# A change to a kernel

A Trainium2 kernel in raw Bass. Each change is traced through the code before it is run; then its result is given, and at the end why.

## The inputs

The reference program's inputs, by name, type and shape:

~~~text
L0_attn_x: float32 [8, 512, 128]
L0_attn_Wq: float32 [128, 128]
L0_attn_bq: float32 [128]
L0_attn_Wk: float32 [128, 128]
L0_attn_bk: float32 [128]
L0_attn_Wv: float32 [128, 128]
L0_attn_bv: float32 [128]
L0_attn_temperature: float32 [16, 1, 1]
L0_ffn_wqkv: float32 [2, 128, 1536]
L0_ffn_q_scale: float32 [2, 64]
L0_ffn_k_scale: float32 [2, 64]
L0_ffn_wo: float32 [2, 512, 128]
L0_ffn_ln_g: float32 [2, 128]
L0_ffn_ln_b: float32 [2, 128]
L0_ffn_w1: float32 [2, 128, 682]
L0_ffn_b1: float32 [2, 682]
L0_ffn_w2: float32 [2, 341, 128]
L0_ffn_b2: float32 [2, 128]
L0_c: float32 [8, 128]
L0_wmod: float32 [128, 768]
~~~

## The kernel

This version passes the check below. Parts that the changes do not touch are left out, as marked.

~~~python
from contextlib import ExitStack
import numpy as np
import concourse.bass as bass
from concourse import mybir
F32 = mybir.dt.float32
F32R = mybir.dt.float32r
BF16 = mybir.dt.bfloat16
ALU = mybir.AluOpType
ACT = mybir.ActivationFunctionType
AX = mybir.AxisListType
P = 128
B, T, D = 8, 512, 128
J = T // P
HA, DA = 16, 8
HQ = 4
L = 2
H, DH, W = 8, 64, 64
INNER = H * DH
PAIRS = H // 2
# ... lines 20 to 31 left out
STEPS = 2 * NG
SLOTS = 3
SLOT_USES = [len(range(k, STEPS, SLOTS)) for k in range(SLOTS)]
E_RING = 4
QZ_SLOTS = 2
LEAD = 2
WEIGH_LAG, VALUE_LAG = 2, 3
RESIDUAL_AT = (2 * NG - 1 + VALUE_LAG) - STEPS + 1
PREP = ["xT", "qT", "k", "v"]
PREP_AT = {"var": 1, "rsqrt": 2, "normal": 4, "xT": 6, "hT": 8, "qT": 9, "queries": 11, "k": 11, "v": 15}
SPLIT_AT = {"k": 13, "v": 17}
STREAMS = 2
B_BANKS = 4
NU = H
PT_LAG, AV_LAG = 2, 3
PR_SLOTS = 4
# ... lines 48 to 62 stand in the diff
            if 0 <= n - PT_LAG < NU:
                out.append(("pT", l, n - PT_LAG))
            if n >= AV_LAG and (n - AV_LAG) % 2:
                out.append(("av", l, (n - AV_LAG) // 2))
        out += [("wo", l), ("tok", l), ("lnT", l)]
        out += [(name, l, c) for name in ("gate", "up") for c in range(3)] + [("w2", l)]
    return out + [("yT",)]
B_USES = bank_uses()
# ... lines 71 to 77 stand in the diff
def merge_m(eng, sem, streams, order):
    for c in order:
        next(streams["xy".index(c)])
        eng.sem_inc(sem, 1)
def last_pass(engine):
    left = BODY[engine].count("x") - HEAD[engine]
    out = ""
    for c in BODY[engine]:
        if c == "y" or left > 0:
            out += c
            left -= c == "x"
    return out
def build(nc, x, wmod, wqkv1, wqkv, wo, w1, w2, cols_in, rows_in_, rotary, out):
    with ExitStack() as ctx:
        def tensor_in(stack, name, shape, dt=F32):
            return stack.enter_context(nc.sbuf_tensor(name, shape, dt))
# ... lines 94 to 97 left out
        def sems(name, n=STREAMS):
            return [sem(f"{name}{s}") for s in range(n)]
# ... lines 100 to 102 left out
        wo_sb = sb("wo_sb", [P, L, PAIRS, D])
# ... lines 104 to 111 left out
        rows = sb("rows", [P, 2 * D + 2 * L * DH])
        bk_bc, bv_bc = rows[:, 0:D], rows[:, D:2 * D]
        scale_bc = rows[:, 2 * D:].rearrange("p (w l d) -> p l w d", w=2, l=L)
        rot = sb("rot", [P, L, J, 2, 2, DH])
# ... lines 116 to 122 left out
        with ExitStack() as a_ctx:
# ... lines 124 to 127 left out
            qT = sa("qT", [D, 2, J, P])
# ... lines 129 to 142 left out
        def each(name, shape, dt=F32):
            return [sb(f"{name}{s}", shape, dt) for s in range(STREAMS)]
        stats1, mv1 = each("stats1_", [P, J, 6]), each("mv1_", [P, J, 2])
        var1, logs1, rstd1, tmp1 = (each(n, [P, J]) for n in ("var1_", "logs1_", "rstd1_", "tmp1_"))
        stats2, mv2 = each("stats2_", [P, J, 6]), each("mv2_", [P, J, 2])
        var2, logs2, rstd02, tmp2 = (each(n, [P, J]) for n in ("var2_", "logs2_", "rstd02_", "tmp2_"))
        y = each("y", [D, T])
        hs = each("hs", [D, T])
        rot_work = each("rot_work", [P, 4, INNER])
        xn2 = [r[:, 0].rearrange("p (j f) -> p j f", j=J) for r in rot_work]
        sq, sinp = [r[:, 0:2] for r in rot_work], [r[:, 2:4] for r in rot_work]
        pr = [r[:, 0:PR_SLOTS].rearrange("p s (w n) -> p s w n", w=4) for r in rot_work]
        work = each("work", [P, 2 * J * INNER])
        qk = [w[:, :].rearrange("p (i w n) -> p i w n", i=J, w=2) for w in work]
        v_al = each("v_al", [P, J, INNER])
        v_sh = [w[:, J * INNER:].rearrange("p (i n) -> p i n", i=J) for w in work]
        oT = [w[:, 0:PAIRS * T].rearrange("p (c t) -> p c t", c=PAIRS) for w in work]
        hn = [w[:, 0:T].rearrange("p (i n) -> p i n", i=J) for w in work]
        h2T = [w[:, T:2 * T] for w in work]
        gel = [[w[:, n * T:(n + 1) * T] for n in (2, 3, 0)] for w in work]
        up = [[w[:, (4 + n) * T:(5 + n) * T] for n in range(3)] for w in work]
# ... lines 164 to 170 stand in the diff
        banks = []
        with ExitStack() as p_ctx:
            for n in range(SLOTS):
                slots.append(p_ctx.enter_context(nc.psum_tensor(f"slot{n}", [P, 2, 512], F32)))
            PREP_BANK = p_ctx.enter_context(nc.psum_tensor("prep_bank", [P, 512], F32))
            O_BANK = p_ctx.enter_context(nc.psum_tensor("o_bank", [P, 512], F32))
        for n in range(STREAMS * B_BANKS):
            banks.append(ctx.enter_context(nc.psum_tensor(f"bank{n}", [P, 512], F32)))
        k_scr = nc.dram_tensor("k_scr", (HQ, HQ, 4, DA, T), F32)
        v_scr = nc.dram_tensor("v_scr", (HQ, HQ, 4, DA, T), F32)
        s_c, s_first, s_w, s_rot = sem("s_c"), sem("s_first"), sem("s_w"), sem("s_rot")
        s_ident, s_mask = sem("s_ident"), sem("s_mask")
        s_mask_done, s_mask_both = sem("s_mask_done"), sem("s_mask_both")
        s_silexp, s_sil, s_mod, s_setup = sem("s_silexp"), sem("s_sil"), sem("s_mod"), sem("s_setup")
        s_gates, s_gated = sem("s_gates"), sem("s_gated")
        s_chain = sem("s_chain")
        marker_sem = sem("marker")
        x_first, x_loaded = sem("x_first"), sem("x_loaded")
        a_full, a_free = sems("a_full", SLOTS), sems("a_free", SLOTS)
# ... lines 190 to 195 left out
        parts_ready, parts_out = sem("parts_ready"), sem("parts_out")
        v_in, k_in = sem("v_in"), sems("k_in", HQ)
        k_zero = sem("k_zero")
        max_ready = sem("max_ready")
        rz_ready, qz_ready = sem("rz_ready"), sem("qz_ready")
        av_done = sem("av_done")
        o_read = sem("o_read")
        x2_ready = sem("x2_ready")
        b_full = [sems(f"b_full{s}_", B_BANKS) for s in range(STREAMS)]
        b_free = [sems(f"b_free{s}_", B_BANKS) for s in range(STREAMS)]
        b_chain = sems("b_chain")
        x2_var, x2_log, x2_rstd = sems("x2_var"), sems("x2_log"), sems("x2_rstd")
        b_var, b_log, b_rstd = sems("b_var"), sems("b_log"), sems("b_rstd")
        xn2_ready = sems("xn2_ready")
        hs_low, hs_up = sems("hs_low"), sems("hs_up")
        sq_ready = sems("sq_ready")
# ... lines 212 to 221 stand in the diff
        stored = sems("stored")
        credited = (a_free + a_free + b_free[0] + b_free[1] + rot_sum + ss_ready + stored
                    + [p_free, parts_out, v_in, av_done, o_read] + k_in)
        def passed(eng, s, n):
            eng.wait_ge(s, n + 1)
        def a_take(pe, b, n, half):
            use = b * SLOT_USES[n % SLOTS] + n // SLOTS
            pe.wait_ge(a_free[n % SLOTS], 2 * use + 1 + half)
            return slots[n % SLOTS][:, half]
        def a_see(eng, b, n):
            eng.wait_ge(a_full[n % SLOTS], b * SLOT_USES[n % SLOTS] + n // SLOTS + 1)
            return slots[n % SLOTS], a_free[n % SLOTS]
        def a_done(eng, b, n):
            use = b * SLOT_USES[n % SLOTS] + n // SLOTS
            eng.wait_ge(a_free[n % SLOTS], 2 * use + 4)
        def p_take(pe, b, step):
            passed(pe, p_free, b * len(PREP) + PREP.index(step))
# ... lines 239 to 242 left out
        def p_done(eng, b, step):
            passed(eng, p_free, b * len(PREP) + PREP.index(step) + 1)
        def b_at(step):
            return B_USE[step] % B_BANKS, B_USE[step] // B_BANKS
        def b_take(pe, s, k, step, *read):
# ... lines 248 to 252 left out
            for mm, nn in need.items():
                passed(pe, b_free[s][mm], k * B_PER[mm] + nn)
            return banks[B_BANKS * s + m], b_full[s][m]
        def b_see(eng, s, k, step):
            m, n = b_at(step)
            eng.wait_ge(b_full[s][m], k * B_PER[m] + n + 1)
            return banks[B_BANKS * s + m], b_free[s][m]
        def b_done(eng, s, k, *steps):
            need = {}
            for step in steps:
                m, n = b_at(step)
                need[m] = max(need.get(m, 0), n + 1)
            for m, n in need.items():
                passed(eng, b_free[s][m], k * B_PER[m] + n)
# ... lines 267 to 270 left out
        def y_done(eng, s, k, l, half):
            if half:
                b_done(eng, s, k, ("wo", l))
            elif l:
                b_done(eng, s, k, ("w2", l - 1))
            else:
                b_done(eng, s, k, ("x2T",))
# ... lines 278 to 282 left out
        def _(sp):
            def load(dst, src, s=s_w):
                sp.dma_start(dst, src).then_inc(s, 16)
            def a_load(b, s):
                sp.dma_start(x_sb[:, b], x[b].rearrange("(p j) f -> p j f", j=J)).then_inc(s, 16)
            def a_parts(b, par):
                passed(sp, v_in, b * 16)
                for hh in range(HQ):
                    passed(sp, k_in[hh], b * 16)
                for n, (scr, parts) in enumerate(((k_scr, (hi, hi, lo, lo)), (v_scr, (hi, lo, hi, lo)))):
                    sp.wait_ge(parts_ready, b * 2 + n + 1)
                    for t, part in enumerate(parts):
                        sp.dma_start(scr[:, :, t].rearrange("q h d s -> (q h) d s"),
                                     part[:, n].rearrange("p j f -> p (j f)").bitcast(F32)).then_inc(parts_out, 16)
                passed(sp, parts_out, b * 16 * 8 + 16 * 8)
                sp.dma_start(v_rows[:, par].bitcast(F32),
                             v_scr[:].rearrange("q h t d s -> (h t d) q s")).then_inc(v_in, 16)
                for hh in range(HQ):
                    if not (isinstance(b, int) and b == 0):
                        sp.wait_ge(max_ready, b * STEPS - STEPS + (hh + 1) * (STEPS // HQ))
# ... lines 303 to 309 stand in the diff
                sp.wait_ge(out_ready[s], k + 1)
                sp.dma_start(out[2 * k + s].rearrange("(p j) f -> p j f", j=J), gated[s]).then_inc(stored[s], 16)
            now = [0] * STREAMS
            def b_stream(s):
                while True:
                    for l in range(L):
                        b_shift_v(s, now[s], l)
                        yield
                    b_store(s, now[s])
                    now[s] = now[s] + 1
                    yield
            load(cols[:], cols_in, s_c)
            load(wmod_sb, wmod, s_c)
            a_load(0, x_first)
            load(rows[:], rows_in_.partition_broadcast(P), s_first)
            load(wqkv1_sb[:], wqkv1, s_first)
# ... lines 326 to 329 left out
            sp.wait_ge(k_zero, 1)
# ... lines 331 to 335 left out
            sp.wait_ge(s_mask_done, 1)
# ... lines 337 to 341 left out
            a_over(sp)
            sp.sem_inc(marker_sem, 1)
            streams = [b_stream(s) for s in range(STREAMS)]
            merge_m(sp, marker_sem, streams, "x" * HEAD["SP"])
            for k in range(B // STREAMS - 1):
                now[:] = [k, k]
                merge_m(sp, marker_sem, streams, BODY["SP"])
            now[:] = [B // STREAMS - 1] * STREAMS
            merge_m(sp, marker_sem, streams, last_pass("SP"))
            for s in range(STREAMS):
                passed(sp, stored[s], 16 * (B // STREAMS))
        @block.gpsimd
        def _(pool):
# ... lines 355 to 367 left out
            pool.wait_ge(s_mask, 3)
            pool.memset(mask[0:W, 0:W], MASKED).then_inc(s_mask_done, 1)
            pool.memset(k_rows[:].bitcast(F32), 0.0).then_inc(k_zero, 1)
            def a_weigh(b, par, g):
                hh, j = GROUPS[g]
                pool.wait_ge(rz_ready, b * NG + g + 1)
                if g == 0:
                    pool.wait_ge(q_copied, b + 1)
                if j >= QZ_SLOTS:
                    passed(pool, av_done, b * NG + g - QZ_SLOTS + 1)
                pool.tensor_tensor(qz[:, hh, j % QZ_SLOTS, :, DA * hh:DA * hh + DA],
                                   qT[:, par, j, :].rearrange("p (q h d) -> p q h d", q=HQ, h=HQ)[:, :, hh, :],
                                   rz[:, g % E_RING, :].unsqueeze(2).broadcast_to([P, HQ, DA]),
                                   ALU.mult).then_inc(qz_ready, 1)
            def b_rotary(s, k, l, n):
                i, w = ROTATIONS[n]
# ... lines 384 to 396 stand in the diff
                                   rz2[s][:, u, :].unsqueeze(2).broadcast_to([P, 4, 2 * W]),
                                   ALU.mult).then_inc(pr_ready[s], 1)
            now = [0] * STREAMS
            def b_stream(s):
                while True:
                    for l in range(L):
                        for n in range(2 * J):
# ... lines 404 to 411 stand in the diff
                                now[s] = now[s] + 1
                            yield
            def a_batch(b, par):
                for g in range(NG):
                    a_weigh(b, par, g)
            a_batch(0, 0)
            for i in range((B - 2) // 2):
                a_batch(2 * i + 1, 1)
                a_batch(2 * i + 2, 0)
            a_batch(B - 1, 1)
            a_over(pool)
            pool.sem_inc(marker_sem, 1)
            streams = [b_stream(s) for s in range(STREAMS)]
            merge_m(pool, marker_sem, streams, "x" * HEAD["POOL"])
            for k in range(B // STREAMS - 1):
                now[:] = [k, k]
                merge_m(pool, marker_sem, streams, BODY["POOL"])
            now[:] = [B // STREAMS - 1] * STREAMS
            merge_m(pool, marker_sem, streams, last_pass("POOL"))
        @block.scalar
        def _(act):
            act.preload_act_table_set(EXP_LN)
            act.wait_ge(s_c, 32)
            act.activation(cT[:, 0, :], c_col, ACT.Exp, scale=-1.0).then_inc(s_silexp, 1)
            def a_rsqrt(b):
# ... lines 437 to 439 left out
                act.activation(rstd0[:], logs[:], ACT.Exp, scale=-0.5).then_inc(a_rstd, 1)
            def a_modulate(b):
                stand(act)
                bank = p_see(act, b, "xT")
                act.activation(hT[:], bank[:].rearrange("p (j n) -> p j n", j=J), ACT.Identity,
                               scale=mod_col[:, b, 0:1], bias=mod_col[:, b, 1:2]).then_inc(p_free, 1)
            def a_queries(b, par):
                bank = p_see(act, b, "qT")
                act.activation(qT[:, par], bank[:].rearrange("p (j n) -> p j n", j=J), ACT.Identity,
                               bias=bq_col).then_inc(p_free, 1)
                act.wait_ge(p_free, b * len(PREP) + 3)
                act.sem_inc(q_copied, 1)
            def a_exp(b, n):
# ... lines 453 to 455 left out
                if half == 0 and not (isinstance(b, int) and b == 0 and g < E_RING):
                    passed(act, av_done, b * NG + g - E_RING + 1)
                for m in range(2):
                    act.activation(E[:, g % E_RING, 2 * half + m, :], slot[:, m], ACT.Exp,
                                   bias=neg_max[:, n, m:m + 1], accum_out=z[:, n, m:m + 1]).then_inc(free, 1)
            def b_rsqrt(s, k, l):
# ... lines 462 to 464 left out
                act.activation(rstd02[s][:], logs2[s][:], ACT.Exp, scale=-0.5).then_inc(b_rstd[s], 1)
            def b_enter_rsqrt(s, k):
# ... lines 467 to 469 left out
                act.activation(rstd1[s][:], logs1[s][:], ACT.Exp, scale=-0.5).then_inc(x2_rstd[s], 1)
            def b_enter(s, k):
                y_rows = y[s][:].rearrange("f (p j) -> f j p", j=J)
                stand(act)
                bank, free = b_see(act, s, k, ("x2T",))
                b = 2 * k + s
                act.activation(y_rows, bank[:].rearrange("p (j n) -> p j n", j=J), ACT.Identity,
                               scale=mod_col[:, b, 2:3], bias=mod_col[:, b, 3:4]).then_inc(free, 1)
# ... lines 478 to 480 left out
            def b_square(s, k, l, n):
                i, w = ROTATIONS[n]
                bank, _ = b_see(act, s, k, ("qk"[w], l, i))
                passed(act, ss_ready[s], (k * L + l) * 2 * J + max(n - 1, 0))
                act.activation(sq[s][:, n % 2], bank[:], ACT.Square).then_inc(sq_ready[s], 1)
            def b_values(s, k, l, i):
                bank, free = b_see(act, s, k, ("v", l, i))
                act.activation(v_al[s][:, i, :], bank[:], ACT.Copy).then_inc(free, 1)
            def b_norm(s, k, l, w):
                act.wait_ge(ss_all[s], (k * L + l) * 2 + 2 - w)
                act.activation(nlog[s][:, :, w, :], ss[s][:, :, w, :], ACT.Ln).then_inc(ss_log[s], 1)
                act.wait_ge(ss_log[s], (k * L + l) * 2 + 2 - w)
                act.activation(rn[s][:, :, w, :], nlog[s][:, :, w, :], ACT.Exp, scale=-0.5).then_inc(ss_rsqrt[s], 1)
            def b_heads(s, k, l, i):
                bank, free = b_see(act, s, k, ("qT", l, i))
                act.activation(qT2[s][:, :, P * i:P * i + P], bank[:].rearrange("p (c t) -> p c t", c=PAIRS),
                               ACT.Copy).then_inc(free, 1)
            def b_keys(s, k, l, i):
                bank, free = b_see(act, s, k, ("kT", l, i))
                act.activation(kT[s][:, :, W + P * i:W + P * i + P], bank[:].rearrange("p (c t) -> p c t", c=PAIRS),
# ... lines 501 to 512 stand in the diff
                if l == 0 and u == 0:
                    passed(act, stored[s], 16 * k)
                if u >= PT_SLOTS:
                    b_see(act, s, k, ("av", l, (u - PT_SLOTS) // 2))
                act.activation(prT[s][:, u % PT_SLOTS], bank[:].rearrange("p (w n) -> p w n", w=4),
                               ACT.Copy).then_inc(free, 1)
            def b_ln(s, k, l):
                bank, free = b_see(act, s, k, ("lnT", l))
                act.activation(h2T[s], bank[:], ACT.Identity, scale=lng_col[l], bias=lnb_col[l]).then_inc(free, 1)
            def b_gelu(s, k, l, c):
                bank, free = b_see(act, s, k, ("gate", l, c))
                act.activation(gel[s][c][0:CH[c]], bank[0:CH[c]], ACT.Gelu, bias=b1_col[l][1][c]).then_inc(free, 1)
            now = [0] * STREAMS
            def b_stream(s):
                while True:
                    b_enter_rsqrt(s, now[s])
                    yield
                    b_enter(s, now[s])
                    yield
                    for l in range(L):
                        b_shift(s, now[s], l, 0)
                        yield
                        for n in range(2 * J):
                            b_square(s, now[s], l, n)
                            yield
                            if n < J:
                                b_values(s, now[s], l, n)
                                yield
                            if n == J + 1:
                                b_norm(s, now[s], l, 1)
                                yield
# ... lines 544 to 552 stand in the diff
                                b_exp(s, now[s], l, u)
                                yield
                            if u >= PT_LAG:
                                b_probsT(s, now[s], l, u - PT_LAG)
                                yield
                        b_shift(s, now[s], l, 1)
                        yield
                        b_rsqrt(s, now[s], l)
                        yield
                        b_ln(s, now[s], l)
                        yield
                        for c in range(3):
                            b_gelu(s, now[s], l, c)
                        act.preload_act_table_set(EXP_LN)
                        if l == L - 1:
                            now[s] = now[s] + 1
# ... lines 569 to 592 left out
            for k in range(B // STREAMS - 1):
                now[:] = [k, k]
                merge_m(act, marker_sem, streams, BODY["ACT"])
# ... lines 596 to 598 left out
        def _(dve):
# ... lines 600 to 610 left out
            s_start, s_link, _ = chained(s_chain, 0)
            ln_start, ln_link, ln_end = chained(ln_chain, LN_CHAIN)
            split_start, split_link, split_end = chained(split_chain, 2)
            b_links = [0] * STREAMS
            def b_link_of(s, k):
                def link(ins):
                    b_links[s] += 1
                    ins.then_inc(b_chain[s], 1)
                    dve.wait_ge(b_chain[s], k * B_CHAIN + b_links[s])
                return link
            def b_link_end(s):
                assert b_links[s] == B_CHAIN, b_links
# ... lines 623 to 627 left out
            def silu():
# ... lines 629 to 631 left out
                dve.tensor_tensor(cT[:, 0, :], c_col, cT[:, 1, :], ALU.mult).then_inc(s_sil, 1)
            def modulation():
# ... lines 634 to 640 left out
                dve.tensor_scalar(bk_bc, bk_bc, temp_col, None, ALU.mult).then_inc(s_setup, 1)
                dve.wait_ge(s_setup, 1)
            def gates():
# ... lines 644 to 649 left out
                s_link(dve.tensor_scalar(gate_sign, raw, 0.0, 2.0, ALU.is_ge, ALU.mult))
                s_link(dve.scalar_tensor_tensor(gate_size, raw, -1.0, raw, ALU.mult, ALU.max))
                s_link(dve.tensor_scalar(gate_size, gate_size, 0.25, None, ALU.max))
                s_link(dve.scalar_tensor_tensor(raw, gate_sign, -1.0, gate_size, ALU.add, ALU.mult))
            def tables():
                dve.wait_ge(s_rot, 16 * L)
                for l in range(L):
                    for w in range(2):
                        sc = scale_bc[:, l, w, :]
                        s_link(dve.tensor_tensor(rot[:, l, :, w, 0, :], rot[:, l, :, w, 0, :],
                                                 sc.unsqueeze(1).broadcast_to([P, J, DH]), ALU.mult))
                        for a in range(2):
                            r = rot[:, l, :, w, 1, 32 * a:32 * a + 32]
                            s_link(dve.tensor_tensor(r, r, sc[:, 32 - 32 * a:64 - 32 * a].unsqueeze(1)
                                                     .broadcast_to([P, J, 32]), ALU.mult))
# ... lines 665 to 673 left out
            def newton(v, r, t, link):
                link(dve.scalar_tensor_tensor(t, v, -0.5, r, ALU.mult, ALU.mult))
                link(dve.tensor_tensor(t, t, r, ALU.mult))
                return dve.scalar_tensor_tensor(r, t, 1.5, r, ALU.add, ALU.mult)
            def normalize(dst, src, mv, rstd):
                for j in range(J):
                    last = dve.tensor_scalar(dst[:, j, :], src[:, j, :], mv[:, j, 0:1], rstd[:, j:j + 1],
                                             ALU.subtract, ALU.mult)
# ... lines 682 to 694 left out
            def a_split(b, n):
                if n == 0:
                    split_start(b)
                    passed(dve, parts_out, b * 16 * 8)
                bank = p_see(dve, b, "kv"[n])
                src = bank[:].rearrange("p (j f) -> p j f", j=J)
                if n == 0:
                    split_link(dve.scalar_tensor_tensor(kf[:, n], src, temp_col,
                                                        bk_bc.unsqueeze(1).broadcast_to([P, J, D]),
                                                        ALU.mult, ALU.add))
                else:
                    split_link(dve.tensor_tensor(kf[:, n], src, bv_bc.unsqueeze(1).broadcast_to([P, J, D]), ALU.add))
# ... lines 707 to 711 left out
            def a_max(b, n):
                slot, _ = a_see(dve, b, n)
                dve.tensor_reduce(neg_max[:, n, :], slot[:], AX.X, ALU.max, negate=True).then_inc(max_ready, 1)
# ... lines 715 to 717 left out
            def a_residual(b):
                passed(dve, av_done, (b + 1) * NG)
                dve.tensor_tensor(o_gated[:], O_BANK[:].rearrange("p (j f) -> p j f", j=J),
                                  gate_bc[:, 0, b, :].unsqueeze(1).broadcast_to([P, J, D]),
                                  ALU.mult).then_inc(o_read, 1)
                passed(dve, o_read, b + 1)
                dve.tensor_tensor(x_sb[:, b], x_sb[:, b], o_gated[:], ALU.add).then_inc(x2_ready, 1)
            def b_enter_var(s, k):
                var_of(x_sb[:, 2 * k + s], stats1[s], mv1[s], var1[s][:], b_link_of(s, k), x2_var[s])
            def b_enter_normalize(s, k):
                dve.wait_ge(x2_rstd[s], k + 1)
                link = b_link_of(s, k)
# ... lines 730 to 734 left out
            def b_rotate(s, k, l, n):
                i, w = ROTATIONS[n]
                dve.wait_ge(sq_ready[s], (k * L + l) * 2 * J + n + 1)
                bank, free = b_see(dve, s, k, ("qk"[w], l, i))
                dve.tensor_tensor(qk[s][:, i, w, :].rearrange("p (h d) -> p h d", h=H),
                                  bank[:].rearrange("p (h d) -> p h d", h=H),
                                  rot[:, l, i, w, 0, :].unsqueeze(1).broadcast_to([P, H, DH]), ALU.mult)
                passed(dve, rot_sum[s], (k * L + l) * 2 * J + max(n - 1, 0))
                dve.tensor_tensor(sinp[s][:, n % 2, :].rearrange("p (h a r) -> p h a r", h=H, a=2),
                                  bank[:].rearrange("p (h a r) -> p h a r", h=H, a=2)[:, :, ::-1, :],
                                  rot[:, l, i, w, 1, :].rearrange("p (a r) -> p a r", a=2).unsqueeze(1)
                                  .broadcast_to([P, H, 2, 32]), ALU.mult).then_inc(free, 1)
                dve.tensor_reduce(ss[s][:, i, w, :], sq[s][:, n % 2, :].rearrange("p (h d) -> p h d", h=H),
                                  AX.X, ALU.add).then_inc(ss_ready[s], 1)
            def b_norm(s, k, l, w):
                passed(dve, ss_ready[s], (k * L + l) * 2 * J + J * (2 - w))
                v = ss[s][:, :, w, :]
                dve.tensor_scalar(v, v, NORM_MIN2, SHIFT2, ALU.max, ALU.mult).then_inc(ss_all[s], 1)
            def b_rnorm(s, k, l, w):
# ... lines 754 to 772 stand in the diff
            def b_heads_out(s, k, l, p):
                bank, free = b_see(dve, s, k, ("av", l, p))
                dve.tensor_copy(oT[s][:, p, :], bank[:]).then_inc(free, 1)
            def b_residual(s, k, l):
                bank, free = b_see(dve, s, k, ("wo", l))
                y_read(dve, s, k, l, 0)
                dve.tensor_tensor(y[s][:], bank[:], y[s][:], ALU.add).then_inc(free, 1)
            def b_ln_var(s, k, l):
                bank, _ = b_see(dve, s, k, ("tok", l))
                var_of(bank[:].rearrange("p (j f) -> p j f", j=J), stats2[s], mv2[s], var2[s][:],
                       b_link_of(s, k), b_var[s])
            def b_ln(s, k, l):
                bank, free = b_see(dve, s, k, ("tok", l))
                dve.wait_ge(b_rstd[s], k * L + l + 1)
                link = b_link_of(s, k)
                link(newton(var2[s][:], rstd02[s][:], tmp2[s][:], link))
                normalize(hn[s], bank[:].rearrange("p (j f) -> p j f", j=J), mv2[s], rstd02[s]).then_inc(free, 1)
            def b_up(s, k, l, c):
                bank, free = b_see(dve, s, k, ("up", l, c))
                b_done(dve, s, k, ("gate", l, c))
                dve.scalar_tensor_tensor(up[s][c][0:CH[c]], bank[0:CH[c]], b1_col[l][0][c],
                                         gel[s][c][0:CH[c]], ALU.add, ALU.mult).then_inc(free, 1)
            def b_down(s, k, l):
                bank, free = b_see(dve, s, k, ("w2", l))
                y_read(dve, s, k, l, 1)
                dve.scalar_tensor_tensor(y[s][:], bank[:], b2_col[l], y[s][:], ALU.add, ALU.add).then_inc(free, 1)
            def b_out(s, k):
                b = 2 * k + s
                bank, free = b_see(dve, s, k, ("yT",))
                dve.tensor_tensor(gated[s], bank[:].rearrange("p (j f) -> p j f", j=J),
                                  gate_bc[:, 1, b, :].unsqueeze(1).broadcast_to([P, J, D]),
                                  ALU.mult).then_inc(free, 1)
                b_done(dve, s, k, ("yT",))
# ... lines 806 to 808 left out
            def b_stream(s):
                while True:
                    b_enter_var(s, now[s])
                    yield
                    b_enter_normalize(s, now[s])
                    yield
                    for l in range(L):
                        b_shift(s, now[s], l, 0)
                        yield
                        for n in range(2 * J):
                            b_rotate(s, now[s], l, n)
                            yield
                            if n == J - 1:
                                b_norm(s, now[s], l, 1)
                                yield
                            if n == J:
                                b_rnorm(s, now[s], l, 1)
                                yield
                        b_norm(s, now[s], l, 0)
                        yield
                        b_pad_v(s, now[s], l)
                        yield
# ... lines 831 to 838 stand in the diff
                                yield
                            if u >= AV_LAG and (u - AV_LAG) % 2:
                                b_heads_out(s, now[s], l, (u - AV_LAG) // 2)
                                yield
                        b_residual(s, now[s], l)
                        yield
                        b_shift(s, now[s], l, 1)
                        yield
                        b_ln_var(s, now[s], l)
                        yield
                        b_ln(s, now[s], l)
                        yield
                        for c in range(3):
                            b_up(s, now[s], l, c)
                            yield
                        b_down(s, now[s], l)
# ... lines 855 to 895 left out
            for s in range(STREAMS):
                s_link(dve.memset(kT[s][:, :, 0:W], 0.0))
# ... lines 898 to 900 left out
            merge_m(dve, marker_sem, streams, "x" * HEAD["DVE"])
            for k in range(B // STREAMS - 1):
                now[:] = [k, k]
                merge_m(dve, marker_sem, streams, BODY["DVE"])
            now[:] = [B // STREAMS - 1] * STREAMS
            merge_m(dve, marker_sem, streams, last_pass("DVE"))
        @block.tensor
        def _(pe):
# ... lines 909 to 914 left out
            def gate_rows():
                for b in range(B):
                    for n, m in enumerate((2, 5)):
                        o = (b % 2) * 2 * D + n * D
                        last = pe.matmul(slots[1 + b // 4][:, b // 2 % 2, o:o + D], sil[:, b:b + 1].broadcast_to([D, P]),
# ... lines 920 to 927 left out
            def a_project_q(b):
                p_done(pe, b, "xT")
                bank = p_take(pe, b, "qT")
# ... lines 931 to 937 left out
            def a_scores(b, par, n):
                g, half = divmod(n, 2)
                hh, j = GROUPS[g]
                if n == 0:
                    passed(pe, v_in, (b + 1) * 16)
                if n % (STEPS // HQ) == 0:
                    passed(pe, k_in[hh], (b + 1) * 16)
# ... lines 945 to 950 left out
            def a_values(b, g):
                hh, j = GROUPS[g]
                pe.wait_ge(qz_ready, b * NG + g + 1)
                if g == 0:
                    passed(pe, o_read, b)
# ... lines 956 to 959 left out
            def a_batch(b, par, first=False, prep=True):
                for n in range(STEPS):
# ... lines 962 to 965 left out
                    if prep:
                        if n == PREP_AT["xT"]:
                            a_transpose(b + 1)
                        if n == PREP_AT["qT"]:
# ... lines 970 to 975 left out
                    elif not first and n <= VALUE_LAG and (n - VALUE_LAG - 1) % 2 == 0:
                        a_values(b - 1, NG + (n - VALUE_LAG - 1) // 2)
            def hs_wait(s, k, l, half):
                pe.wait_ge(hs_low[s], (k * L + l) * 2 + half + 1)
                pe.wait_ge(hs_up[s], (k * L + l) * 2 + half + 1)
            def b_enter(s, k):
                pe.wait_ge(xn2_ready[s], k + 1)
                bank, full = b_take(pe, s, k, ("x2T",))
                for j in range(J):
                    last = pe.transpose(bank[:, P * j:P * (j + 1)], xn2[s][:, j, :], ident[:])
                last.then_inc(full, 1)
            def b_project(s, k, l, i, c):
                if (i, c) == (0, 1):
                    hs_wait(s, k, l, 0)
                bank, full = b_take(pe, s, k, ("qkv"[c], l, i))
# ... lines 991 to 1000 stand in the diff
                last.then_inc(full, 1)
            def b_scores(s, k, l, p):
                tiles = [(t, l, i) for t in ("qT", "kT") for i in range(J)] if p == 0 else []
                bank, full = zip(*(b_take(pe, s, k, ("sim", l, 2 * p + h), *tiles) for h in range(2)))
                for h in range(2):
                    r = slice(W * h, W * h + W)
                    for c in range(2):
                        pe.matmul(bank[h][W * c:W * c + W, :], ident_h[r, r], mask[r, 2 * W * c:2 * W * (c + 4)],
                                  start=True, stop=False)
                for m in range(J):
                    for h in range(2):
                        r = slice(W * h, W * h + W)
                        for c in range(2):
                            n = 2 * m + c
                            last = pe.matmul(bank[h][W * c:W * c + W, 2 * W * m:2 * W * (m + 1)],
                                             qT2[s][r, p, W * n:W * (n + 1)], kT[s][r, p, W * n:W * (n + 2)],
# ... lines 1017 to 1019 left out
            def b_probsT(s, k, l, u):
                pe.wait_ge(pr_ready[s], (k * L + l) * NU + u + 1)
# ... lines 1022 to 1025 left out
            def b_values(s, k, l, p):
# ... lines 1027 to 1030 left out
                for n in range(NW):
                    v = v_al[s][:, n // 2] if n % 2 else v_sh[s][:, n // 2]
                    for h in range(2):
                        last = pe.matmul(bank[W * h:W * h + W, W * n:W * (n + 1)],
                                         v[:, P * p + DH * h:P * p + DH * (h + 1)],
# ... lines 1036 to 1038 left out
            def b_project_out(s, k, l):
                bank, full = b_take(pe, s, k, ("wo", l))
                for p in range(PAIRS):
                    b_done(pe, s, k, ("av", l, p))
                    last = pe.matmul(bank[:], wo_sb[:, l, p, :], oT[s][:, p, :], start=(p == 0), stop=(p == PAIRS - 1))
# ... lines 1044 to 1059 left out
            def b_down(s, k, l):
                bank, full = b_take(pe, s, k, ("w2", l))
                for c in range(3):
                    b_done(pe, s, k, ("up", l, c))
# ... lines 1064 to 1066 left out
                y_rows = y[s][:].rearrange("f (p j) -> f j p", j=J)
                bank, full = b_take(pe, s, k, ("yT",), ("w2", L - 1))
                for j in range(J):
                    last = pe.transpose(bank[:, P * j:P * (j + 1)], y_rows[:, j, :], ident[:])
                last.then_inc(full, 1)
            now = [0] * STREAMS
            def b_stream(s):
                while True:
                    b_enter(s, now[s])
                    yield
                    for l in range(L):
                        for i in range(J):
                            for c in (1, 2):
                                b_project(s, now[s], l, i, c)
                                yield
# ... lines 1082 to 1089 stand in the diff
                            if u < NU and u % 2 == 0:
                                b_scores(s, now[s], l, u // 2)
                                yield
                            if PT_LAG <= u < NU + PT_LAG:
                                b_probsT(s, now[s], l, u - PT_LAG)
                                yield
                            if u >= AV_LAG and (u - AV_LAG) % 2:
                                b_values(s, now[s], l, (u - AV_LAG) // 2)
                                yield
                        b_project_out(s, now[s], l)
                        yield
                        b_ln_in(s, now[s], l)
                        yield
                        b_ln_out(s, now[s], l)
                        yield
                        for a in (1, 0):
# ... lines 1106 to 1136 left out
            merge_m(pe, marker_sem, streams, "x" * HEAD["PE"])
            for k in range(B // STREAMS - 1):
                now[:] = [k, k]
                merge_m(pe, marker_sem, streams, BODY["PE"])
            now[:] = [B // STREAMS - 1] * STREAMS
            merge_m(pe, marker_sem, streams, last_pass("PE"))
def laid_out(inputs):
    a = {n[3:]: np.asarray(v) for n, v in inputs.items()}
# ... lines 1145 to 1157 left out
    return {
# ... lines 1159 to 1161 left out
        "wo": a["ffn_wo"].reshape(L, PAIRS, P, D).transpose(2, 0, 1, 3),
# ... lines 1163 to 1168 left out
def rotary_tables():
    half = np.arange(0, DH, 2, dtype=np.float32)
    inv = (np.float32(1.0) / np.float32(10000.0) ** (half / np.float32(DH))).astype(np.float32)
# ... lines 1172 to 1174 left out
    base = (half + np.float32(0.4 * DH)) / np.float32(1.4 * DH)
    power = (t - T // 2) / np.float32(W // 2)
    scale = base[None, :].astype(np.float32) ** power[:, None]
    scale = np.concatenate([scale, scale], -1).astype(np.float64)
    sign = np.where(np.arange(DH) < DH // 2, -1.0, 1.0)
    cos, sin = np.cos(freqs), np.sin(freqs) * sign
    q = np.stack([cos * scale, sin * scale], 1) * 8.0 * 1024.0
    k = np.stack([cos / scale, sin / scale], 1) * 1024.0
    tab = np.stack([q, k], 1).astype(np.float32)
    return np.ascontiguousarray(tab.reshape(J, P, 2, 2, DH).transpose(1, 0, 2, 3, 4))
def kernel(**inputs):
# ... lines 1186 to 1189 left out
    for name, a in laid_out(inputs).items():
# ... lines 1191 to 1197 left out
~~~

## The check

Each version is built for the chip and then run in the instruction-level simulator with its race detector on. The run must end, and the outputs must be finite and agree with the reference within bounds. A version can fail by a data race, a semaphore race, a deadlock, NaN or inf, wrong values, a read of memory that it has not written, or a refusal by the build. The simulator fills memory that was never written with NaN and refuses most reads of bytes that still belong to an earlier tile.

## Change 1, to the kernel above

~~~diff
--- before.py
+++ after.py
@@ -48,15 +48,14 @@
 ROTATIONS = [(i, w) for w in (1, 0) for i in range(J)]
 PT_SLOTS = 4
 LN_CHAIN = 2 + 3
-B_CHAIN = LN_CHAIN + (2 * 2 + PAIRS + LN_CHAIN) * L
+B_CHAIN = LN_CHAIN + (2 * 2 + LN_CHAIN) * L
 def bank_uses():
     out = [("x2T",)]
     for l in range(L):
         for i in range(J):
             out += [("k", l, i), ("v", l, i)]
         out += [("q", l, i) for i in range(J)]
-        for i in range(J):
-            out += [("qT", l, i), ("kT", l, i)]
+        out += [(name, l, i) for name in ("kT", "qT") for i in range(J)]
         for n in range(NU + AV_LAG):
             if n < NU and n % 2 == 0:
                 out += [("sim", l, n), ("sim", l, n + 1)]
@@ -71,7 +70,7 @@
 B_USE = {s: i for i, s in enumerate(B_USES)}
 B_PER = [len(range(k, len(B_USES), B_BANKS)) for k in range(B_BANKS)]
 HEAD = {"PE": 0, "DVE": 0, "ACT": 0, "POOL": 0, "SP": 0}
-BODY = {n: "x" * g + "y" * g for n, g in {'PE': 94, 'DVE': 79, 'ACT': 88, 'POOL': 40, 'SP': 3}.items()}
+BODY = {n: "x" * g + "y" * g for n, g in {'PE': 94, 'DVE': 87, 'ACT': 88, 'POOL': 48, 'SP': 3}.items()}
 def merge(streams, order):
     for c in order:
         next(streams["xy".index(c)])
@@ -164,7 +163,7 @@
         ss, rn, nt, nlog = (each(n, [P, J, 2, H]) for n in ("ss", "rn", "nt", "nlog"))
         kT = each("kT", [P, PAIRS, W + T])
         qT2 = each("qT2_", [P, PAIRS, T])
-        top2, neg2, z2, rz2 = (each(n, [P, NU, 4]) for n in ("top2_", "neg2_", "z2_", "rz2_"))
+        neg2, z2, rz2 = (each(n, [P, NU, 4]) for n in ("neg2_", "z2_", "rz2_"))
         prT = each("prT", [P, PT_SLOTS, 4, P])
         gated = [p[:, 0] for p in prT]
         slots = []
@@ -212,10 +211,10 @@
         rot_sum = sems("rot_sum")
         ss_ready = sems("ss_ready")
         ss_all, ss_log, ss_rsqrt, rn_ready = sems("ss_all"), sems("ss_log"), sems("ss_rsqrt"), sems("rn_ready")
-        k_ready = sems("k_ready")
+        k_ready, q_ready = sems("k_ready"), sems("q_ready")
         v_pad = sems("v_pad")
         v_shifted = sems("v_shifted")
-        bias2 = sems("bias2")
+        max2 = sems("max2")
         rz2_ready = sems("rz2_ready")
         pr_ready = sems("pr_ready")
         out_ready = sems("out_ready")
@@ -303,7 +302,7 @@
                     sp.dma_start(k_rows[32 * hh:32 * hh + 32, hh].bitcast(F32),
                                  k_scr[:, hh].rearrange("q t d s -> (t d) q s")).then_inc(k_in[hh], 16)
             def b_shift_v(s, k, l):
-                b_done(sp, s, k, ("kT", l, J - 1))
+                b_done(sp, s, k, ("qT", l, J - 1))
                 sp.dma_start(v_sh[s][W:P, :, :], v_al[s][0:W, :, :]).then_inc(v_shifted[s], 16)
                 sp.dma_start(v_sh[s][0:W, 1:J, :], v_al[s][W:P, 0:J - 1, :]).then_inc(v_shifted[s], 16)
             def b_store(s, k):
@@ -384,13 +383,13 @@
                 b_done(pool, s, k, ("qk"[w], l, i))
                 pool.tensor_tensor(qk[s][:, i, w, :], qk[s][:, i, w, :], sinp[s][:, n % 2, :],
                                    ALU.add).then_inc(rot_sum[s], 1)
-            def b_scale(s, k, l, i):
+            def b_scale(s, k, l, i, w):
                 if i == 0:
-                    pool.wait_ge(rn_ready[s], (k * L + l) * 2 + 1)
-                passed(pool, rot_sum[s], (k * L + l) * 2 * J + i + 1)
-                v = qk[s][:, i, 1].rearrange("p (h d) -> p h d", h=H)
-                pool.tensor_tensor(v, v, rn[s][:, i, 1, :].unsqueeze(2).broadcast_to([P, H, DH]),
-                                   ALU.mult).then_inc(k_ready[s], 1)
+                    pool.wait_ge(rn_ready[s], (k * L + l) * 2 + 2 - w)
+                passed(pool, rot_sum[s], (k * L + l) * 2 * J + J * (1 - w) + i + 1)
+                v = qk[s][:, i, w].rearrange("p (h d) -> p h d", h=H)
+                pool.tensor_tensor(v, v, rn[s][:, i, w, :].unsqueeze(2).broadcast_to([P, H, DH]),
+                                   ALU.mult).then_inc((q_ready, k_ready)[w][s], 1)
             def b_probs(s, k, l, u):
                 pool.wait_ge(rz2_ready[s], (k * L + l) * NU + u + 1)
                 pool.tensor_tensor(pr[s][:, u % PR_SLOTS], pr[s][:, u % PR_SLOTS],
@@ -404,8 +403,11 @@
                             b_rotary(s, now[s], l, n)
                             yield
                             if n >= J:
-                                b_scale(s, now[s], l, n - J)
-                                yield
+                                b_scale(s, now[s], l, n - J, 1)
+                                yield
+                        for i in range(J):
+                            b_scale(s, now[s], l, i, 0)
+                            yield
                         for u in range(NU):
                             b_probs(s, now[s], l, u)
                             if (l, u) == (L - 1, NU - 1):
@@ -501,12 +503,12 @@
                                ACT.Copy).then_inc(free, 1)
             def b_exp(s, k, l, u):
                 bank, free = b_see(act, s, k, ("sim", l, u))
-                act.wait_ge(bias2[s], (k * L + l) * PAIRS + u // 2 + 1)
+                act.wait_ge(max2[s], (k * L + l) * NU + u + 1)
                 if u >= PR_SLOTS:
                     b_see(act, s, k, ("pT", l, u - PR_SLOTS))
                 for w in range(4):
                     last = act.activation(pr[s][:, u % PR_SLOTS, w, :], bank[:, 2 * W * w:2 * W * (w + 1)], ACT.Exp,
-                                          scale=rn[s][:, w, 0, u:u + 1], bias=neg2[s][:, u, w:w + 1], accum_out=z2[s][:, u, w:w + 1])
+                                          bias=neg2[s][:, u, w:w + 1], accum_out=z2[s][:, u, w:w + 1])
                 last.then_inc(free, 1)
             def b_probsT(s, k, l, u):
                 bank, free = b_see(act, s, k, ("pT", l, u))
@@ -544,9 +546,10 @@
                         b_norm(s, now[s], l, 0)
                         yield
                         for i in range(J):
+                            b_keys(s, now[s], l, i)
+                            yield
+                        for i in range(J):
                             b_heads(s, now[s], l, i)
-                            yield
-                            b_keys(s, now[s], l, i)
                             yield
                         for u in range(NU + PT_LAG):
                             if u < NU:
@@ -754,19 +757,12 @@
                 dve.wait_ge(ss_rsqrt[s], (k * L + l) * 2 + 2 - w)
                 newton(ss[s][:, :, w, :], rn[s][:, :, w, :], nt[s][:, :, w, :], b_link_of(s, k)).then_inc(rn_ready[s], 1)
             def b_pad_v(s, k, l):
-                b_see(dve, s, k, ("kT", l, J - 1))
+                b_see(dve, s, k, ("qT", l, J - 1))
                 dve.memset(v_sh[s][0:W, 0, :], 0.0).then_inc(v_pad[s], 1)
-            def b_max(s, k, l, p):
-                for u in (2 * p, 2 * p + 1):
-                    bank, _ = b_see(dve, s, k, ("sim", l, u))
-                    last = dve.tensor_reduce(top2[s][:, u, :], bank[:].rearrange("p (w n) -> p w n", w=4), AX.X, ALU.max,
-                                             negate=True)
-                b_link_of(s, k)(last)
-                if p == 0:
-                    dve.wait_ge(rn_ready[s], (k * L + l + 1) * 2)
-                dve.tensor_tensor(neg2[s][:, 2 * p:2 * p + 2, :], top2[s][:, 2 * p:2 * p + 2, :],
-                                  rn[s][:, :, 0, 2 * p:2 * p + 2].rearrange("p m h -> p h m"),
-                                  ALU.mult).then_inc(bias2[s], 1)
+            def b_max(s, k, l, u):
+                bank, _ = b_see(dve, s, k, ("sim", l, u))
+                dve.tensor_reduce(neg2[s][:, u, :], bank[:].rearrange("p (w n) -> p w n", w=4), AX.X, ALU.max,
+                                  negate=True).then_inc(max2[s], 1)
             def b_sums(s, k, l, u):
                 b_done(dve, s, k, ("sim", l, u))
                 dve.reciprocal(rz2[s][:, u, :], z2[s][:, u, :]).then_inc(rz2_ready[s], 1)
@@ -831,8 +827,8 @@
                         b_rnorm(s, now[s], l, 0)
                         yield
                         for u in range(NU + AV_LAG):
-                            if u < NU and u % 2 == 0:
-                                b_max(s, now[s], l, u // 2)
+                            if u < NU:
+                                b_max(s, now[s], l, u)
                                 yield
                             if 1 <= u <= NU:
                                 b_sums(s, now[s], l, u - 1)
@@ -991,10 +987,7 @@
                 pe.matmul(bank[:], hs[s][:, P * i:P * (i + 1)], wqkv_sb[:, l, INNER * c:INNER * (c + 1)],
                           start=True, stop=True).then_inc(full, 1)
             def b_heads(s, k, l, i, w):
-                if w:
-                    pe.wait_ge(k_ready[s], (k * L + l) * J + i + 1)
-                else:
-                    passed(pe, rot_sum[s], (k * L + l) * 2 * J + J + i + 1)
+                pe.wait_ge((q_ready, k_ready)[w][s], (k * L + l) * J + i + 1)
                 bank, full = b_take(pe, s, k, (("qT", "kT")[w], l, i))
                 for p in range(PAIRS):
                     last = pe.transpose(bank[:, P * p:P * (p + 1)], qk[s][:, i, w, P * p:P * (p + 1)], ident[:])
@@ -1082,8 +1075,8 @@
                         for i in range(J):
                             b_project(s, now[s], l, i, 0)
                             yield
-                        for i in range(J):
-                            for w in range(2):
+                        for w in (1, 0):
+                            for i in range(J):
                                 b_heads(s, now[s], l, i, w)
                                 yield
                         for u in range(NU + AV_LAG):
~~~

### Trace

Step 1. The hunks in order.
- B_CHAIN loses PAIRS per layer. `bank_uses` lists four kT, then four qT, instead of alternating pairs.
- BODY: DVE 79 to 87, POOL 40 to 48.
- Buffer `top2` goes; `neg2`, `z2`, `rz2` stay.
- Semaphores: `q_ready` is added, `bias2` becomes `max2`.
- SP `b_shift_v` waits on qT J-1 instead of kT J-1.
- Pool `b_scale` takes w. It scales `qk[:, i, w]` by `rn[:, i, w]` and increments `q_ready` or `k_ready`. The Pool stream gains four w=0 steps per layer.
- ACT `b_exp` waits on `max2` and drops `scale=rn`. The ACT stream copies all keys, then all heads.
- DVE `b_pad_v` waits on qT J-1. `b_max` handles one u and writes `neg2` directly. The DVE stream calls it eight times.
- PE `b_heads` waits on `q_ready` or `k_ready`; its loop runs w=1 first.

Step 2. Counts. B_CHAIN was 5 + (4+4+5)*2 = 31 and is now 5 + (4+5)*2 = 23. The links per layer are two in each of two `b_rnorm` calls and five in the layer norm. The removed `b_max` link accounts for the four dropped.
DVE steps per layer before: shift 1, rotate 8, norm and rnorm 4, pad 1, max 4, sums 8, heads_out 4, then residual, shift, ln_var, ln, three up and down, 8. That is 38, and 2*38 + 2 enter steps + 1 out step = 79. Four more maxima per layer give 87.
Pool per layer: 8 rotary + 4 scale + 8 probs = 20, and 40 in all; four more per layer give 48. Both constants agree.

Step 3. Bank order. Index 0 is x2T; 1 to 8 are k and v; 9 to 12 are q. kT takes 13 to 16 and qT takes 17 to 20, then sim starts at 21. The PE loop `for w in (1, 0): for i in range(J)` issues kT 0..3, then qT 0..3. ACT drains keys, then heads. All three orders agree.
qT 3 is index 20: bank 0, use 5, so `b_see` on it needs `b_full[s][0] >= 6` for k=0. The bank 0 uses up to there are indices 0, 4, 8, 12, 16, 20, so the sixth increment can come only from qT 3.

Step 4. Is the new Pool work ordered after its inputs? For w=0, i=0, l=0, k=0 it executes `pool.wait_ge(rn_ready[s], (k * L + l) * 2 + 2 - w)`, which is `rn_ready >= 2`. For w=1 the value is 1. `passed(pool, rot_sum[s], ... + J * (1 - w) + i + 1)` gives 0+4+0+1, which waits for value 6. `passed` adds one and `rot_sum` is in `credited`, so an initial credit of one is plausible; the crediting code is left out. That is the sixth sum under a credit: rotation n=4, i=0, w=0, is the fifth sum, plus the credit gives 6. ROTATIONS puts w=1 first, so n = 4+i is (i, 0). The index is right.

Step 5. Who raises `rn_ready` to 2? The only printed increment is in DVE `b_rnorm`: `newton(...).then_inc(rn_ready[s], 1)`. In the DVE stream `if n == J: b_rnorm(s, now[s], l, 1)` raises it to 1. The second call, `b_rnorm(s, now[s], l, 0)`, is the context line just before `for u in range(NU + AV_LAG)`.

Step 6. What does DVE do just before that second call? The printed order after the rotation loop is `b_norm(s, now[s], l, 0)`, yield, `b_pad_v(s, now[s], l)`, yield, then at line 831 `b_rnorm(s, now[s], l, 0)`. The lines are contiguous, and the diff does not move the call. Before the change `b_pad_v` waited on kT 3, which needed only `k_ready`, hence `rn_ready >= 1`. That value was already reached at n == J.
Now it begins with `b_see(dve, s, k, ("qT", l, J - 1))`.

Step 7. Follow that wait for s=0, k=0, l=0.
- DVE waits for `b_full[0][0] >= 6`, which is PE's qT 3.
- PE `b_heads(s, k, l, i, 0)` executes `pe.wait_ge((q_ready, k_ready)[w][s], (k * L + l) * J + i + 1)`. For i=0 this needs `q_ready[0] >= 1`, and for i=3 it needs 4.
- Pool raises `q_ready[0]` only in `b_scale(..., w=0)`, which first waits for `rn_ready[0] >= 2`.
- `rn_ready[0]` stands at 1, and its next increment lies behind the waiting DVE instruction.
This closes a cycle DVE, PE, Pool, DVE.

Step 8. Could the other stream break it? `merge_m` interleaves generators at build time, but each engine has one in-order instruction stream. A blocked `dve.wait_ge` of stream x also blocks stream y. The semaphores are per stream, so stream y cannot raise `rn_ready[0]`. Could `q_ready` carry an initial credit? It is not in the `credited` list. Even with one credit, qT 3 needs 4. Could ACT help? Its `b_norm` w=0 waits for `ss_all >= 2`, which DVE's `b_norm` gives; it writes `rn` and raises `ss_rsqrt`, but never `rn_ready`. No escape appears.

Step 9. The remaining places.
`neg2` is written by `b_max` and read by `b_exp` after `max2 >= (k * L + l) * NU + u + 1`, one increment per u, so the counts match.
`pr` overlaps `sq` and `sinp`. A sim tile follows qT, which follows `q_ready` and therefore the Pool reads of `sinp`; the `max2` increment comes after the DVE reductions of `sq` on a FIFO engine.
SP `b_shift_v` overwrites `qk` rows i=2,3. Waiting for qT 3 freed covers the earlier kT transposes, since the Trainium skill's "TensorE: Matmul & The Clock Gate" has matmuls complete in program order.
The Pool multiply has only SBUF operands, so its lack of PSUM access is no obstacle. No operand is illegal here.

Step 10. Weighing. Nothing found in the counts, bank order or operands fails earlier. The cycle of step 7 does not depend on timing: the first feed-forward layer of the first batch pair should reach it on every schedule. The forecast is that DVE stops in `b_pad_v`, PE before qT 0 and Pool before its first w=0 scale, so the run never ends.

Verdict before the run: it deadlocks (chance of passing: 2 in 100).

### Result

The version deadlocked.

~~~text
DeadlockException: Deadlock detected!
simulate(): machine quiescent with 7 timeline(s) still parked — deadlock:
  Core 0: DVE waits for PE, PE waits for PL, PL waits for DVE.
  Core 0: DVE is stuck at I-7526 (Memset, kernel.py:761): b_full0_0 (Sem148) is 5 and must be >= 6. PE I-12767 (Matmult, kernel.py:993) would add 1, but comes 22 instructions after I-12742, where PE is stuck; 98 more instructions would add to it.
  Core 0: PE is stuck at I-12742 (EventSemaphore, just before kernel.py:993): q_ready0 (Sem200) is 0 and must be >= 1. PL I-751 (TensorTensor, kernel.py:391) would add 1, but comes 1 instruction after I-750, where PL is stuck; 31 more instructions would add to it.
  Core 0: PL is stuck at I-750 (EventSemaphore, just before kernel.py:391): rn_ready0 (Sem196) is 1 and must be >= 2. DVE I-7533 (TensorScalarPtr, kernel.py:680) would add 1, but comes 4 instructions after I-7526, where DVE is stuck; 14 more instructions would add to it.
  Core 0: ACT is stuck at I-3219 (Activation, kernel.py:498): b_full0_1 (Sem149) is 4 and must be >= 5. PE I-12746 (Matmult, kernel.py:993) would add 1, but comes 4 instructions after I-12742, where PE is stuck; 99 more instructions would add to it.
  Core 0: SP is stuck at I-272 (DMACopy, kernel.py:306): b_free0_0 (Sem156) is 6 and must be >= 7. ACT I-3228 (Activation, kernel.py:498) would add 1, but comes 6 instructions after I-3219, where ACT is stuck; 98 more instructions would add to it.
~~~

## Trying a fix

Step 7 found it. DVE's Memset in `b_pad_v` needs `b_full0_0` 6, at 5; PE needs `q_ready0` 1, at 0; PL needs `rn_ready0` 2, at 1, from I-7533, behind that Memset. The second `b_rnorm` must precede `b_pad_v`; an earlier wait would let zeros overwrite `qk`.

~~~diff
--- before.py
+++ after.py
@@ -823,7 +823,7 @@
                         b_norm(s, now[s], l, 0)
                         yield
+                        b_rnorm(s, now[s], l, 0)
+                        yield
                         b_pad_v(s, now[s], l)
-                        yield
-                        b_rnorm(s, now[s], l, 0)
                         yield
                         for u in range(NU + AV_LAG):
~~~

With `b_rnorm` first, DVE needs only `ss_rsqrt` from ACT's `b_norm`, which stands before the key copies. `rn_ready` then reaches 2, Pool scales the queries, and PE issues qT 3 for `b_pad_v`. DVE's 87 steps and 23 links stay unchanged. The memset still follows the last transpose of `qk`. The remaining risk lies in the mask, no longer multiplied by `rn`, and in left-out waits; passing is likely. Chance of passing: 88 in 100.

The patched version passed the check.

The run confirms the reordering: the version ends, its outputs agree with the reference and no race is reported, so the forecast's worry about the mask did not come true here. The patched version was not run on a chip. This is a cure: it moves `b_rnorm` ahead of the wait, adds no semaphore or wait, and keeps the whole change. The try's words on "an earlier wait" are too wide: the zeros cover only `qk[s][0:W, 2, 0]`, so a wait for qT 2 would protect `qk` too. In the old order it would deadlock all the same, because qT 2 also needs `q_ready`.

## Why change 1 failed

The rule comes from the code: each engine's stream runs in order, so an increment must not stand behind a wait that depends on it. The Trainium skill's "Debugging Trainium Hangs" names an unsatisfiable set of semaphore waits as a cause of hangs, so a chip would hang too (not run).

The first kernel had the same order, pad before the second `b_rnorm`. It was safe there: the qT transposes waited on `rot_sum` and their banks, and the kT transposes on `k_ready` and their banks. Of `rn_ready`, `k_ready` needs only 1, which the first `b_rnorm` raises before the pad.

The trace in hindsight. The forecast of the deadlock was right, by the real cause. Steps 5 to 7 decided it.

Two wordings are false. Step 4 says "the sixth sum under a credit"; the awaited sum is the fifth, and it brings the value to 6 only with a credit of one. Step 6 says kT 3 "needed only `k_ready`"; PE also issued the qT transposes ahead of it, each waiting on `rot_sum`.

Step 4's credit rested on left-out lines. The message prints no value of `rot_sum`; it shows `q_ready0` at 0, so that semaphore has no credit, which settles step 8's question.

To carry over. When a change adds or moves a wait, follow the awaited increment back through every engine that it depends on. Check that no wait ahead of such an increment in its engine's stream depends on what stands behind the new wait.
